# A change to a kernel

A Trainium2 kernel in raw Bass. Each change is traced through the code before it is run; then its result is given, and at the end why.

## The inputs

From the reference program:

~~~python
kernel_name = 'mk_decoder_preln_d1_seqx_r4_f9e012'
~~~

The reference program's inputs, by name, type and shape:

~~~text
x: float32 [1, 2048, 256]
ctx_1024: float32 [1, 1601, 256]
mask_BxSxS2_bf1: bool [1, 2048, 1601]
L0_attn_Wq: float32 [256, 256]
L0_attn_bq: float32 [256]
L0_attn_Wv: float32 [256, 256]
L0_attn_bv: float32 [256]
L0_attn_anomaly_matrix: float32 [256, 256]
L0_xattn_Wq: float32 [256, 256]
L0_xattn_Wkv: float32 [256, 512]
L0_xattn_Wo: float32 [256, 256]
L0_ffn_W1: float32 [4, 256, 1024]
L0_ffn_b1: float32 [4, 1024]
L0_ffn_W2: float32 [4, 1024, 256]
L0_ffn_b2: float32 [4, 256]
L0_ffn_Wg: float32 [256, 4]
L0_ffn_bg: float32 [4]
~~~

## The kernel

This version passes the check below. Parts that the changes do not touch are left out, as marked.

~~~python
from contextlib import ExitStack
import numpy as np
import concourse.bass as bass
from concourse import mybir
ALU = mybir.AluOpType
ACT = mybir.ActivationFunctionType
AX = mybir.AxisListType
F32 = mybir.dt.float32
F32R = mybir.dt.float32r
F16 = mybir.dt.float16
BF16 = mybir.dt.bfloat16
U8 = mybir.dt.uint8
I32 = mybir.dt.int32
U32 = mybir.dt.uint32
P = 128
N = 2048
D = 256
C = D // P
T = N // P
M = 1601
H = 4
HD = D // H
KB = 402
MP = 4 * KB
MC = -(-M // P)
MLAST = M - (MC - 1) * P
NB = N // 512
E = 4
DF = 1024
FC = DF // P
EPS = 1e-5
PAD_BIAS = -3.38e38
MAX_CAP = 3.0e38
MASKED = 3.4e38
REGION = N + P
SPARE = E * REGION
REC = D + 4
BLOCKS = T + E - 1
XROWS = SPARE + E * P
V_TOP = 4096.0
SELF_TOP = 16384.0
P_TOP = 16384.0
XHALF = 2 * 512
RING = 4
NOBODY = 65536.0
WE = 2 * C * DF
NG = -(-MC // 4)
XG = [range(4 * g, min(4 * g + 4, MC)) for g in range(NG)]
BANKS = {("x", 2, 2): 0, ("x", 2, 3): 1, ("xn",): 2, ("x", 3, 0): 0, ("xq",): 2, ("qs",): 2,
# ... lines 50 to 53 left out
def stage_of(use):
    if use[0] in ("s", "sum"):
        return 0
    if use[0] in ("xn", "xq", "qs") or (use[0] == "x" and (use[1] < 2 or use[1:] in ((2, 0), (2, 1)))):
        return 1
    return 2
def build(nc, io):
    with ExitStack() as ctx:
        emit(nc, io, ctx)
def emit(nc, io, ctx):
    def sb(name, shape, dt, on=None):
        return (on or ctx).enter_context(nc.sbuf_tensor(name, shape, dt))
    def sem(name):
        return ctx.enter_context(nc.semaphore(name))
    u_dram = nc.dram_tensor("u_dram", [T, P, 2 * C, P], F32, kind="Internal").ap()
    rows_dram = nc.dram_tensor("rows_dram", [XROWS, REC], F32, kind="Internal").ap()
    w1_dram = nc.dram_tensor("w1_dram", [2, T, P, 512], F32, kind="Internal").ap()
    w2_dram = nc.dram_tensor("w2_dram", [2, T, P, 512], F32, kind="Internal").ap()
    scores = ctx.enter_context(nc.psum_tensor("scores", [P, 4, 512], F32))
    flip = ctx.enter_context(nc.psum_tensor("flip", [P, 3, 512], F32))
    self_out = flip[:, 2, :]
    cross_out = ctx.enter_context(nc.psum_tensor("cross_out", [P, 512], F32))
    ident = sb("ident", [P, P], F32)
    barrier = sb("barrier", [P, 4], F32)
    below = sb("below", [P, P], BF16)
    ones = sb("ones", [P, P], BF16)
# ... lines 80 to 117 left out
    keep = ctx.enter_context(ExitStack())
    keys_self = sb("keys_self", [P, 2, C, N], F32R, keep)
    vals_self = sb("vals_self", [P, T, 2, D], F16, keep)
    exp_self = sb("exp_self", [P, N], F32, keep)
    ps_self = sb("ps_self", [P, 4, 2, 512], F16, keep)
    constants_set = sem("constants_set")
    s_wload = [sem(f"s_wload{i}") for i in range(8)]
    x_rows_loaded = [sem(f"x_rows_loaded{g}") for g in range(4)]
    biases_loaded = sem("biases_loaded")
    pro = ExitStack()
    w_raw = sb("w_raw", [P, 3, C, D], F32, pro)
    w_self = sb("w_self", [P, 3, 2, C, D], F32R, pro)
    x_all = sb("x_all", [P, T, D], F32, pro)
    xt_pro = sb("xt_pro", [P, 2, 2, C, 512], F32R, pro)
    u_out = sb("u_out", [P, 4, 2 * C, P], F32R, pro)
    v_tmp = sb("v_tmp", [P, 2, D], F32, pro)
    v_bound = sb("v_bound", [P, 6], F32, pro)
    bound16 = sb("bound16", [P, 1], BF16, pro)
    stats_pro = sb("stats_pro", [P, T, 6], F32, pro)
    mv_pro = sb("mv_pro", [P, T, 2], F32, pro)
# ... lines 138 to 143 left out
    bq_col = sb("bq_col", [P, C], F32, pro)
# ... lines 145 to 208 left out
    rows_scaled = sem("rows_scaled")
    self_w_hi = sem("self_w_hi")
    self_w_lo = sem("self_w_lo")
    pro_flipped = sem("pro_flipped")
    pro_xt_hi = sem("pro_xt_hi")
    pro_xt_lo = sem("pro_xt_lo")
    pro_q_ready = sem("pro_q_ready")
    pro_q_hi = sem("pro_q_hi")
    pro_q_lo = sem("pro_q_lo")
    pro_u_ready = sem("pro_u_ready")
    u_hi_ready = sem("u_hi_ready")
    u_lo_ready = sem("u_lo_ready")
    u_stored = sem("u_stored")
    pro_v_ready = sem("pro_v_ready")
    pro_v_biased = sem("pro_v_biased")
    pro_v_hi = sem("pro_v_hi")
    bound_step = sem("bound_step")
    bound_summed = sem("bound_summed")
# ... lines 227 to 346 left out
    def bank(use):
        return BANKS[use]
    GROUPS = N // 512
    def value_chunks(n):
        return range(MC * n // (2 * H), MC * (n + 1) // (2 * H))
    block = ctx.enter_context(nc.Block())
    CONSTANTS = 15
    MIDDLE = 5
    def run_pipeline(eng, body, tiles=1):
        for j in (0, 1, 2):
            body(j, j)
        with eng.Fori(3, T - tiles, tiles) as j:
            for n in range(tiles):
                body(j + n, MIDDLE)
        for j in (T - 1, T, T + 1):
            body(j, j)
    def run_blocks(eng, body):
        for b in range(RING + 1):
            body(b, b)
        with eng.Fori(RING + 1, BLOCKS - 1 - RING, RING) as b:
            for n in range(RING):
                body(b + n, RING + 1 + n)
        for b in (BLOCKS - 2, BLOCKS - 1, BLOCKS):
            body(b, b)
# ... lines 371 to 387 left out
        def store_u(g):
            sp.wait_ge(u_lo_ready, C * (g + 1))
            sp.wait_ge(u_hi_ready, C * (g + 1))
            sp.dma_start(u_dram[4 * g:4 * g + 4].rearrange("t p c s -> p t c s"), u_out[:, :, :, :].bitcast(F32)).then_inc(u_stored, 16)
# ... lines 392 to 402 left out
        def loads_a(t):
            sp.dma_start(u_tile[:, :, :].bitcast(F32), u_dram[bass.ds(t, 1), :, :, :].rearrange("a p c s -> p (a c) s")).then_inc(u_loaded, 16)
        def loads_x(t):
            sp.dma_start(x_tile[:, :], io["x"][bass.ds(t * P, P), :]).then_inc(x_loaded, 16)
        def loads_m(t):
            sp.dma_start(mask_tile[:, :], io["mask"][bass.ds(t * P, P), :]).then_inc(mask_loaded, 16)
        w1_pieces = io["W1"].rearrange("e (q r) (s f) -> (e q) (r s) f", q=4, s=2)
        w2_pieces = io["W2"].rearrange("e (q r p) d -> (e q) p r d", q=4, p=P)
        def load_piece(t):
            sp.dma_start(w_piece[:, 0, :].bitcast(F32), w1_pieces[bass.ds(t, 1), :, :].rearrange("a p f -> p (a f)")).then_inc(piece_loaded, 16)
            sp.dma_start(w_piece[:, 1, :].bitcast(F32).rearrange("p (r d) -> p r d", r=2),
                         w2_pieces[bass.ds(t, 1), :, :, :].rearrange("a p r d -> p (a r) d")).then_inc(piece_loaded, 16)
        def keep_piece(t):
            for part, held in ((0, w_high), (1, w_piece)):
                sp.dma_start(w1_dram[part, bass.ds(t, 1), :, :].rearrange("a p f -> p (a f)"), held[:, 0, :].bitcast(F32)).then_inc(piece_kept, 16)
                sp.dma_start(w2_dram[part, bass.ds(t, 1), :, :].rearrange("a p f -> p (a f)"), held[:, 1, :].bitcast(F32)).then_inc(piece_kept, 16)
        regions = rows_dram[0:SPARE, :].rearrange("(e b p) c -> b p e c", e=E, p=P)
        def first_pads():
            sp.dma_start(regions[0, :, :, :], pads[:, :].unsqueeze(1).broadcast_to([P, E, REC])).then_inc(pads_out, 16)
        def pad_block(t):
            sp.wait_ge(pads_out, 16 * t)
            sp.dma_start(regions[bass.ds(t, 1), :, :, :].rearrange("a p e c -> p (a e) c"),
                         pads[:, :].unsqueeze(1).broadcast_to([P, E, REC])).then_inc(pads_out, 16)
# ... lines 426 to 456 left out
        def load_w1(e):
            whole = w1s[:, e * WE:(e + 1) * WE].bitcast(F32).rearrange("p (two c f) -> p two c f", two=2, c=C)
            for part in range(2):
                sp.dma_start(whole[:, part, :, :], w1_parts[part, e, :, :, :].rearrange("c p f -> p c f")).then_inc(w1_loaded, 16)
        def load_w2(e):
            whole = w2s[:, e * WE:(e + 1) * WE].bitcast(F32).rearrange("p (two q f) -> p two q f", two=2, q=4)
            for part in range(2):
                sp.dma_start(whole[:, part, :, :], w2_parts[part, e, :, :, :].rearrange("q p f -> p q f")).then_inc(w2_loaded, 16)
# ... lines 465 to 481 left out
        def load_rows(b, k):
            if k >= 1:
                sp.wait_ge(rows_loaded, 16 * b)
            row = sp.value_load(table[0:1, 0, bass.ds(b, 1)], min_val=0, max_val=XROWS - P)
            sp.dma_start(rows[:, k % RING, :], rows_dram[bass.ds(row, P), :]).then_inc(rows_loaded, 16)
        for b in range(2):
            load_rows(b, b)
        def blocks(b, k):
            if k < BLOCKS - 2:
                if k >= 2:
                    sp.wait_ge(f_base, b - 1)
                    sp.wait_ge(f_who, b - 1)
                load_rows(b + 2, k + 2)
# ... lines 495 to 497 left out
    def _(pool):
# ... lines 499 to 545 left out
        def body(j, k):
# ... lines 547 to 576 left out
            if c:
# ... lines 578 to 580 left out
                pool.wait_ge(token_set, j - 1)
                pool.tensor_scalar(token[:, :], token[:, :], float(P), 1.0, ALU.add, ALU.mult).wait_op(constants_set, CONSTANTS, "sem-ge").then_inc(token_next, 1)
                pool.wait_ge(x2_ready, j - 1)
                pool.wait_ge(dest_ready, j - 1)
                pool.wait_ge(pads_out, 16 * (j - 1))
                pool.indirect_dma_start(out=rows_dram[:, :], out_offset=bass.IndirectOffsetOnAxis(ap=dest_i[:, 0:1], axis=0),
                                        in_=record[:, :], in_offset=None).wait_op(constants_set, CONSTANTS, "sem-ge").then_inc(routed, 16)
        run_pipeline(pool, body)
        last_row = pool.to_reg(N - 1)
        def blocks(b, k):
            def norm(b, k):
                pool.wait_ge(f_eps, b + 1)
                pool.tensor_tensor(rs_f[:, 1:2], rs_f[:, 0:1], minus_half[:, 0:1], ALU.pow).then_inc(f_rstd, 1)
                if k >= RING:
                    pool.wait_ge(f_stored, 16 * (b - RING + 1))
                pool.wait_ge(rows_loaded, 16 * (b + 1))
                pool.tensor_copy(who[:, k % RING, :], rows[:, k % RING, D:D + 1]).wait_op(constants_set, CONSTANTS, "sem-ge").then_inc(f_who, 1)
# ... lines 598 to 613 left out
    def _(pe):
        def three(out, lhs, rhs, first=True, last=True):
            n = 0
            for c in range(C):
                for a, b in ((0, 0), (0, 1), (1, 0)):
                    mm = pe.matmul(out, lhs(a, c), rhs(b, c), start=(n == 0 and first), stop=(n == 3 * C - 1 and last))
                    n += 1
            return mm
        def self_u(g):
            for o in range(C):
                if g == 0:
                    pe.wait_ge(self_w_lo, 3)
                pe.wait_ge(pro_q_lo, C * (g + 1))
                if g:
                    pe.wait_ge(u_lo_ready, C * (g - 1) + o + 1)
                if g == 0 and o == 1:
                    pe.wait_ge(bound_step, 3)
                out = self_out if o == 0 else cross_out
                three(out[:, :], lambda a, c: w_self[:, 2, a, c, o * P:(o + 1) * P],
                      lambda b, c: keys_self[:, b, c, g * 512:(g + 1) * 512]).then_inc(pro_u_ready, 1)
        pe.wait_ge(constants_set, CONSTANTS)
        def flip_x_pro(g):
            for c in range(C):
                if g:
                    pe.wait_ge(rows_scaled, 4 * (g + 1))
                    pe.wait_ge(pro_xt_lo, C * (g - 1) + c + 1)
                for n in range(4):
                    if g == 0:
                        pe.wait_ge(rows_scaled, n + 1)
                    tr = pe.transpose(flip[:, c, n * P:(n + 1) * P], x_all[:, 4 * g + n, c * P:(c + 1) * P], ident[:, :])
                tr.then_inc(pro_flipped, 1)
        flip_x_pro(0)
        for g in range(GROUPS):
            if g == 0:
                pe.wait_ge(self_w_lo, 1)
            pe.wait_ge(pro_xt_lo, C * (g + 1))
            for o in range(C):
                if g:
                    pe.wait_ge(pro_q_lo, C * (g - 1) + o + 1)
                three(scores[:, o, :], lambda a, c: w_self[:, 0, a, c, o * P:(o + 1) * P],
                      lambda b, c: xt_pro[:, g % 2, b, c, :]).then_inc(pro_q_ready, 1)
            if g == 0:
                pe.wait_ge(bound_step, 2)
                pe.matmul(cross_out[:, 0:1], ones[:, :], bound16[:, :], start=True, stop=True).then_inc(bound_summed, 1)
            if g < GROUPS - 1:
                flip_x_pro(g + 1)
            if g == 0:
                pe.wait_ge(self_w_lo, 2)
            for n in range(4):
                if g and n % 2 == 0:
                    pe.wait_ge(pro_v_biased, 4 * (g - 1) + n + 2)
                three(scores[:, 2 + n // 2, (n % 2) * D:(n % 2 + 1) * D] , lambda a, c: xt_pro[:, g % 2, a, c, n * P:(n + 1) * P],
                      lambda b, c: w_self[:, 1, b, c, :]).then_inc(pro_v_ready, 1)
            self_u(g)
        for m in range(MC):
            rows = P if m < MC - 1 else MLAST
            if m == 0:
                pe.wait_ge(cross_w_lo, 2)
            pe.wait_ge(ctx_lo, (m * P + rows - 1) // KB + 1)
            if m >= 2:
                pe.wait_ge(cross_v_copied, m - 1)
            three(flip[0:rows, m % 2, 0:D], lambda a, c: ctx_t[:, a, c, m * P:m * P + rows],
                  lambda b, c: wv_cross[:, b, c, :]).then_inc(cross_v_ready, 1)
        for g in range(4):
            for h in range(H):
                if g:
                    pe.wait_ge(cross_k_lo, H * (g - 1) + h + 1)
                elif h < 2:
                    pe.wait_ge(pro_q_lo, C * GROUPS)
                else:
                    pe.wait_ge(pro_v_biased, 4 * GROUPS)
                three(scores[:, h, 0:KB], lambda a, c: wk_dup[:, a, c, h, :, :],
                      lambda b, c: ctx_t[:, b, c, g * KB:(g + 1) * KB]).then_inc(cross_k_ready, 1)
        pe.wait_ge(cross_k_lo, 4 * H)
        def self_scores(j, k, n):
            if n == 0:
                pe.wait_ge(u_loaded, 16 * (j + 1))
            if k >= 2:
                pe.wait_ge(cross_max_half if n < 2 else cross_max_ready, 4 * (j - 1))
            elif k == 1:
                pe.wait_ge(self_exp, 1 + n // 2)
            three(scores[:, n, :], lambda a, c: u_tile[:, a * C + c, :],
                  lambda b, c: keys_self[:, b, c, n * 512:(n + 1) * 512]).then_inc(scores_ready, 1)
        def self_flip(j, k, g):
            use = ("s", g)
            if g % 2 == 0:
                pe.wait_ge(self_exp, 2 * j + g // 2 + 1)
            for n in range(4):
                m = 4 * g + n
                tr = pe.transpose(flip[:, bank(use), n * P:(n + 1) * P], exp_self[:, m * P:(m + 1) * P], ident[:, :])
            tr.then_inc(self_flipped, 1)
        def self_values(j, k, g):
            pe.wait_ge(self_p_lo, 4 * j + g + 1)
            for n in range(4):
                m = 4 * g + n
                for a, b in ((0, 0), (0, 1), (1, 0)):
                    mm = pe.matmul(self_out[:, 0:D], ps_self[:, g, a, n * P:(n + 1) * P], vals_self[:, m, b, :],
                                   start=(m == 0 and a == 0 and b == 0), stop=(m == T - 1 and a == 1))
            mm.then_inc(self_p_used, 1)
        def cross_scores(j, k, h, half):
            if h == 0 and half == 0:
                pe.wait_ge(qt_ready, j)
            if h == 0 and k < T:
                pe.wait_ge(self_exp, 2 * j + half + 1)
            if h > 0 or k >= T:
                pe.wait_ge(cross_max_ready if half else cross_max_half, 4 * (j - 1) + h)
            for n in (2 * half, 2 * half + 1):
                for part in range(2):
                    mm = pe.matmul(scores[:, n, 0:KB], qt[:, h, :], keys_cross[:, part, h, n * KB:(n + 1) * KB],
                                   start=(part == 0), stop=(part == 1))
            mm.then_inc(cross_scores_ready, 1)
        def cross_flip(j, k, h, g):
            use = ("x", h, g)
            t = j - stage_of(use)
            if g % 2 == 0:
                pe.wait_ge(cross_exp_ready, 8 * t + 2 * h + g // 2 + 1)
            for n, m in enumerate(XG[g]):
                rows = P if m < MC - 1 else MLAST
                tr = pe.transpose(flip[0:rows, bank(use), n * P:(n + 1) * P], exp_cross[:, h % 2, m * P:m * P + rows], ident[:, :])
            tr.then_inc(cross_flipped, 1)
        def cross_values(j, k, h, g):
            t = j - (2 if (h, g) in ((2, 0), (2, 1)) else stage_of(("x", h, g)))
            pe.wait_ge(cross_p_lo, 16 * t + 4 * h + g + 1)
            if h == 0 and g == 0 and k >= 2:
                pe.wait_ge(o_summed, t)
            for n, m in enumerate(XG[g]):
                rows = P if m < MC - 1 else MLAST
                pe.matmul(cross_out[:, h * P:(h + 1) * P], ps_cross[0:rows, g, 0, n * P:(n + 1) * P],
                          vals_cross[0:rows, m, h, :, :], start=(m == 0), stop=False, skip_group_check=True)
                mm = pe.matmul(cross_out[:, h * P:h * P + HD], ps_cross[0:rows, g, 1, n * P:(n + 1) * P],
                               vals_cross[0:rows, m, h, 0, :], start=False, stop=(m == MC - 1), skip_group_check=True)
            mm.then_inc(cross_p_used, 1)
        def small(use, j, k, ready, value, filled, work):
            pe.wait_ge(ready, value)
            work(flip[:, bank(use), :]).then_inc(filled, 1)
        def flip_row(src):
            def work(out):
                for c in range(C):
                    tr = pe.transpose(out[:, c * P:(c + 1) * P], src[:, c * P:(c + 1) * P], ident[:, :])
                return tr
            return work
        def flip_queries(out):
            for h in range(H):
                tr = pe.transpose(out[:, h * P:(h + 1) * P], qs[:, h, :, :].bitcast(F32), ident[:, :])
            return tr
        def gate(out):
            for c in range(C):
                mm = pe.matmul(out[:, 0:E], x3t[:, c, :], wg[:, c, :], start=(c == 0), stop=(c == C - 1))
            return mm
        def rank(out):
            pe.matmul(out[:, 0:E], below[:, :], onehot16[:, :], start=True, stop=True)
            return pe.matmul(out[:, E:2 * E], ones[:, :], onehot16[:, :], start=True, stop=True)
# ... lines 766 to 924 left out
        def warm(count):
            for n in range(count):
                pe.transpose(scores[:, 3, 0:P], ident[:, :], ident[:, :])
# ... lines 928 to 930 left out
        def flip_x(b, k):
            pe.wait_ge(f_xn, b + 1)
            for c in range(C):
                tr = pe.transpose(self_out[:, c * P:(c + 1) * P], xn_f[:, c * P:(c + 1) * P], ident[:, :])
            tr.then_inc(f_x_flipped, 1)
        def blocks(b, k):
            if k == 0:
                flip_x(0, 0)
            if k >= 1:
                for n in range(2):
                    pe.wait_ge(f_gelu, 2 * (b - 1) + n + 1)
                    for c in range(4):
                        f = 4 * n + c
                        tr = pe.transpose(flip[:, n, c * P:(c + 1) * P], hidden[:, f * P:(f + 1) * P], ident[:, :])
                    tr.then_inc(f_h_flipped, 1)
            if k < BLOCKS:
                off = pe.value_load(table[0:1, 3, bass.ds(b, 1)], min_val=0, max_val=(E - 1) * WE)
# ... lines 948 to 951 left out
                for n in range(2):
                    three(scores[:, n, :], lambda a, c: xt_f[:, a, c, :],
                          lambda p, c: w1s[:, bass.ds(off + (p * C + c) * DF + n * 512, 512)]).then_inc(f_h, 1)
            if k < BLOCKS - 1:
                flip_x(b + 1, k + 1)
            if k >= 1:
# ... lines 958 to 962 left out
                for f in range(FC):
                    if f % 4 == 0:
                        pe.wait_ge(f_ht_lo, 2 * (b - 1) + f // 4 + 1)
                    for a, p in ((0, 0), (0, 1), (1, 0)):
                        mm = pe.matmul(cross_out[:, 0:D], ht[:, a, f, :], w2s[:, bass.ds(off2 + (p * FC + f) * D, D)],
                                       start=(f == 0 and a == 0 and p == 0), stop=(f == FC - 1 and a == 1))
                mm.then_inc(f_y, 1)
        run_blocks(pe, blocks)
    @block.scalar
    def _(act):
        def copy(out, in_, **kw):
            return act.activation(out, in_, ACT.Copy, **kw)
        act.wait_ge(self_w_loaded, 16 * 3)
        for n in range(3):
            copy(w_self[:, n, 0, :, :], w_raw[:, n, :, :]).then_inc(self_w_hi, 1)
        def u_hi(g):
            for o in range(C):
                act.wait_ge(pro_u_ready, C * g + o + 1)
                if g:
                    act.wait_ge(u_stored, 16 * g)
                out = self_out if o == 0 else cross_out
                act.activation(u_out[:, :, o, :], out[:, :].rearrange("p (t s) -> p t s", t=4), ACT.Copy,
                               scale=1.0 / 16.0).then_inc(u_hi_ready, 1)
        def xt_hi_pro(g):
            for c in range(C):
                act.wait_ge(pro_flipped, C * g + c + 1)
                if g >= 2:
                    act.wait_ge(pro_v_ready, 4 * (g - 1))
                    act.wait_ge(pro_q_ready, C * (g - 1))
                copy(xt_pro[:, g % 2, 0, c, :], flip[:, c, :]).then_inc(pro_xt_hi, 1)
        xt_hi_pro(0)
        act.wait_ge(biases_loaded, 64)
        for g in range(GROUPS):
            for o in range(C):
                act.wait_ge(pro_q_ready, C * g + o + 1)
                act.activation(keys_self[:, 0, o, g * 512:(g + 1) * 512], scores[:, o, :], ACT.Identity,
                               bias=bq_col[:, o:o + 1]).then_inc(pro_q_hi, 1)
            if g < GROUPS - 1:
                xt_hi_pro(g + 1)
            for n in range(4):
                act.wait_ge(pro_v_biased, 4 * g + n + 1)
                act.wait_ge(self_scale_step, 2)
                act.activation(vals_self[:, 4 * g + n, 0, :], v_tmp[:, n % 2, :], ACT.Copy,
                               scale=self_scale[:, 0:1]).then_inc(pro_v_hi, 1)
            u_hi(g)
            if g == 0:
                act.wait_ge(cross_w_loaded, 64)
                for dup in range(2):
                    copy(wk_dup[:, 0, :, :, dup, :], w2_raw[:, 0, :, :].rearrange("p c (h d) -> p c h d", h=H)).then_inc(cross_w_hi, 1)
                for n, w in ((1, wv_cross), (2, wq_cross), (3, wo_cross)):
                    copy(w[:, 0, :, :], w2_raw[:, n, :, :]).then_inc(cross_w_hi, 1)
            act.wait_ge(ctx_loaded, 16 * (g + 1))
            act.wait_ge(v_scale_step, 1)
            copy(ctx_t[:, 0, :, g * KB:min((g + 1) * KB, M)], ctx_raw[:, :, 0:min(KB, M - g * KB)]).then_inc(ctx_hi, 1)
        for m in range(MC):
            rows = P if m < MC - 1 else MLAST
            act.wait_ge(cross_v_ready, m + 1)
            act.wait_ge(v_pool_step, 1)
            copy(v_f32[0:rows, m, :], flip[0:rows, m % 2, 0:D]).then_inc(cross_v_copied, 1)
        act.wait_ge(u_stored, 16 * GROUPS)
        act.wait_ge(u_lo_ready, C * GROUPS)
        act.wait_ge(pro_v_lo, 4 * GROUPS)
        for g in range(4):
            for h in range(H):
                act.wait_ge(cross_k_ready, H * g + h + 1)
                copy(keys_cross[:, 0, h, g * KB:(g + 1) * KB], scores[:, h, 0:KB]).then_inc(cross_k_hi, 1)
                if g >= 2:
                    for m in value_chunks(H * (g - 2) + h):
                        act.wait_ge(v_scale_step, 4)
                        act.activation(vals_cross[:, m, :, 0, :], v_f32[:, m, :].rearrange("p (h d) -> p h d", h=H), ACT.Copy,
                                       scale=v_scale[:, 0:1]).then_inc(cross_v_hi, 1)
        copy(barrier[:, 0:1], ident[:, 0:1]).then_inc(prologue_done, 1)
        act.wait_ge(prologue_done, 3)
        def piece_high(j):
            act.wait_ge(piece_loaded, 32 * (j + 1))
            copy(w_high[:, :, :], w_piece[:, :, :].bitcast(F32)).then_inc(piece_hi, 1)
        def cross_hi(j, k, h, g):
            use = ("x", h, g)
            t = j - stage_of(use)
            act.wait_ge(cross_flipped, 16 * t + 4 * h + g + 1)
            if h + g + k > 3 + 0:
                pass
            w = len(XG[g]) * P
            rows = P if g < NG - 1 else MLAST
            if not (k == 1 and h == 0):
                act.wait_ge(cross_p_used, 16 * t + 4 * h + g - 3)
            copy(ps_cross[0:rows, g, 0, 0:w], flip[0:rows, bank(use), 0:w]).then_inc(cross_p_hi, 1)
        def self_hi(j, k, g):
            act.wait_ge(self_flipped, 4 * j + g + 1)
            if k >= 1:
                act.wait_ge(self_p_used, 4 * j + g - 3)
            copy(ps_self[:, g, 0, :], flip[:, bank(("s", g)), :], scale=P_TOP).then_inc(self_p_hi, 1)
# ... lines 1055 to 1126 left out
        def self_exps(j, k, half):
            if half == 0:
                act.wait_ge(self_max, j + 1)
                if k >= 1:
                    act.wait_ge(self_p_used, 4 * j)
                    act.wait_ge(x1_ready, j)
            banks = slice(half * NB // 2, (half + 1) * NB // 2)
            act.activation(exp_self[:, half * N // 2:(half + 1) * N // 2].rearrange("p (n s) -> p n s", n=NB // 2),
                           scores[:, banks, :], ACT.Exp, bias=sneg[:, 0:1],
                           accum_out=sden[:, half:half + 1]).then_inc(self_exp, 1)
        def cross_exp(j, k, h, half):
            if half == 0:
                act.wait_ge(cross_max_ready, 4 * (j - 1) + h + 1)
                if h == 0 and k >= 2:
                    act.wait_ge(o_step, 3 * (j - 1))
            cols = slice(XHALF, MP) if half else slice(0, XHALF)
            act.activation(exp_cross[:, h % 2, cols], exp_cross[:, h % 2, cols], ACT.Exp, bias=xneg[:, h % 2, 1:2],
                           scale=-1.0, accum_out=xden[:, half, h:h + 1]).then_inc(cross_exp_ready, 1)
# ... lines 1145 to 1147 left out
        def blocks(b, k):
            def x_hi_f(b):
                act.wait_ge(f_x_flipped, b + 1)
                copy(xt_f[:, 0, :, :], self_out[:, 0:D].rearrange("p (c s) -> p c s", c=C)).then_inc(f_xt_hi, 1)
            def gelu(b, n):
                act.wait_ge(f_bias, 2 * b + n + 1)
                cols = slice(n * 512, (n + 1) * 512)
                act.activation(hidden[:, cols], hidden[:, cols], ACT.Gelu).then_inc(f_gelu, 1)
            if k == 0:
                x_hi_f(0)
            if k >= 1:
                for n in range(2):
                    act.wait_ge(f_h_flipped, 2 * (b - 1) + n + 1)
                    if k >= 2:
                        act.wait_ge(f_y, b - 1)
                    copy(ht[:, 0, 4 * n:4 * n + 4, :], flip[:, n, :].rearrange("p (c s) -> p c s", c=4)).then_inc(f_ht_hi, 1)
            if k < BLOCKS:
                gelu(b, 0)
# ... lines 1166 to 1171 left out
    def _(dve):
        def low(out, full, hi):
            return dve.tensor_tensor(out, full, hi, ALU.subtract)
        def statistics_pro(g):
            tiles = range(4 * g, 4 * g + 4)
            dve.wait_ge(x_rows_loaded[g], 16)
            for t in tiles:
                dve.bn_stats(stats_pro[:, t, :], x_all[:, t, :]).then_inc(pro_stats, 1)
            dve.wait_ge(pro_stats, 8 * g + 4)
            for t in tiles:
                dve.bn_aggr(mv_pro[:, t, :], stats_pro[:, t, :]).then_inc(pro_stats, 1)
            dve.wait_ge(pro_stats, 8 * g + 8)
            dve.tensor_scalar(var_eps[:, 4 * g:4 * g + 4], mv_pro[:, 4 * g:4 * g + 4, 1], EPS, None, ALU.add).then_inc(pro_var_ready, 1)
        def scale_rows(g):
            cols = slice(4 * g, 4 * g + 4)
            dve.wait_ge(pro_powers, 2 * g + 2)
            dve.scalar_tensor_tensor(out=norms[:, cols], in0=rstd_pro[:, cols], scalar=float(D) ** 0.5, in1=std_pro[:, cols],
                                     op0=ALU.mult, op1=ALU.mult).then_inc(norm_step, 1)
            dve.wait_ge(norm_step, 4 * g + 1)
            dve.tensor_scalar(norm_eps[:, cols], norms[:, cols], 1e-9, None, ALU.add).then_inc(norm_step, 1)
            dve.wait_ge(norm_step, 4 * g + 2)
            dve.reciprocal(norm_inv[:, cols], norm_eps[:, cols]).then_inc(norm_step, 1)
            dve.wait_ge(norm_step, 4 * g + 3)
            dve.tensor_tensor(row_scale[:, cols], norm_inv[:, cols], rstd_pro[:, cols], ALU.mult).then_inc(norm_step, 1)
            dve.wait_ge(norm_step, 4 * g + 4)
            for t in range(4 * g, 4 * g + 4):
                dve.tensor_scalar(x_all[:, t, :], x_all[:, t, :], mv_pro[:, t, 0:1], row_scale[:, t:t + 1],
                                  ALU.subtract, ALU.mult).then_inc(rows_scaled, 1)
        def xt_lo_pro(g):
            for c in range(C):
                dve.wait_ge(pro_xt_hi, C * g + c + 1)
                low(xt_pro[:, g % 2, 1, c, :], flip[:, c, :], xt_pro[:, g % 2, 0, c, :].bitcast(F32)).then_inc(pro_xt_lo, 1)
        def u_lo(g):
            for o in range(C):
                dve.wait_ge(u_hi_ready, C * g + o + 1)
                out = self_out if o == 0 else cross_out
                dve.scalar_tensor_tensor(out=u_out[:, :, C + o, :], in0=out[:, :].rearrange("p (t s) -> p t s", t=4),
                                         scalar=1.0 / 16.0, in1=u_out[:, :, o, :].bitcast(F32), op0=ALU.mult,
                                         op1=ALU.subtract).then_inc(u_lo_ready, 1)
        dve.memset(ctx_t[:, :, :, M:MP].bitcast(F32), 0.0).then_inc(v_scale_step, 1)
        statistics_pro(0)
        statistics_pro(1)
        scale_rows(0)
        for n in range(3):
            dve.wait_ge(self_w_hi, n + 1)
            low(w_self[:, n, 1, :, :], w_raw[:, n, :, :], w_self[:, n, 0, :, :].bitcast(F32)).then_inc(self_w_lo, 1)
            if n == 1:
                xt_lo_pro(0)
                dve.tensor_tensor_reduce(v_tmp[:, :, :].rearrange("p c n -> p (c n)"), w_raw[:, 1, :, :].rearrange("p c n -> p (c n)"),
                                         w_raw[:, 1, :, :].rearrange("p c n -> p (c n)"), 1.0, 0.0, ALU.mult, ALU.add,
                                         v_bound[:, 0:1]).then_inc(bound_step, 1)
                scale_rows(1)
                dve.wait_ge(bound_step, 1)
                dve.tensor_scalar(bound16[:, :], v_bound[:, 0:1], 1.02, None, ALU.mult).then_inc(bound_step, 1)
        dve.wait_ge(biases_loaded, 64)
        for g in range(GROUPS):
            for o in range(C):
                dve.wait_ge(pro_q_hi, C * g + o + 1)
                cols = slice(g * 512, (g + 1) * 512)
                dve.scalar_tensor_tensor(out=keys_self[:, 1, o, cols], in0=scores[:, o, :], scalar=bq_col[:, o:o + 1],
                                         in1=keys_self[:, 0, o, cols].bitcast(F32), op0=ALU.add,
                                         op1=ALU.subtract).then_inc(pro_q_lo, 1)
            if g == 0:
                dve.wait_ge(bound_summed, 1)
                dve.tensor_copy(v_bound[:, 1:2], cross_out[:, 0:1]).then_inc(bound_step, 1)
            if g < GROUPS - 1:
                xt_lo_pro(g + 1)
            if g < GROUPS - 2:
                statistics_pro(g + 2)
            if g == 0:
                dve.tensor_reduce(v_bound[:, 3:4], bv_row[:, :], AX.X, ALU.max, apply_absolute_value=True).then_inc(bound_step, 1)
                dve.wait_ge(bound_step, 4)
                dve.wait_ge(bound_rooted, 1)
                dve.tensor_tensor(v_bound[:, 4:5], v_bound[:, 2:3], v_bound[:, 3:4], ALU.add).then_inc(bound_step, 1)
                dve.wait_ge(bound_step, 5)
                dve.tensor_scalar(v_bound[:, 5:6], v_bound[:, 4:5], 1e-30, 1.0 / SELF_TOP, ALU.max, ALU.mult).then_inc(bound_step, 1)
                dve.wait_ge(bound_step, 6)
                dve.reciprocal(self_scale[:, 0:1], v_bound[:, 5:6]).then_inc(self_scale_step, 1)
                dve.tensor_scalar(self_scale[:, 1:2], v_bound[:, 5:6], 1.0 / P_TOP, None, ALU.mult).then_inc(self_scale_step, 1)
                dve.wait_ge(self_scale_step, 2)
            for n in range(4):
                dve.wait_ge(pro_v_ready, 4 * g + n - n % 2 + 2)
                if 4 * g + n >= 2:
                    dve.wait_ge(pro_v_hi, 4 * g + n - 1)
                    dve.wait_ge(pro_v_lo, 4 * g + n - 1)
                dve.tensor_tensor(v_tmp[:, n % 2, :], scores[:, 2 + n // 2, (n % 2) * D:(n % 2 + 1) * D], bv_row[:, :],
                                  ALU.add).then_inc(pro_v_biased, 1)
                if n % 2:
                    for m in (n - 1, n):
                        dve.wait_ge(pro_v_hi, 4 * g + m + 1)
                        dve.wait_ge(pro_v_biased, 4 * g + m + 1)
                        dve.scalar_tensor_tensor(out=vals_self[:, 4 * g + m, 1, :], in0=v_tmp[:, m % 2, :], scalar=self_scale[:, 0:1],
                                                 in1=vals_self[:, 4 * g + m, 0, :], op0=ALU.mult,
                                                 op1=ALU.subtract).then_inc(pro_v_lo, 1)
            if g < GROUPS - 2:
                scale_rows(g + 2)
# ... lines 1268 to 1276 left out
            if g == 1:
                for n, w in ((1, wv_cross), (2, wq_cross), (3, wo_cross)):
                    dve.wait_ge(cross_w_hi, 2 + n)
                    low(w[:, 1, :, :], w2_raw[:, n, :, :], w[:, 0, :, :].bitcast(F32)).then_inc(cross_w_lo, 1)
            dve.wait_ge(ctx_hi, g + 1)
            cols = slice(g * KB, min((g + 1) * KB, M))
            low(ctx_t[:, 1, :, cols], ctx_raw[:, :, 0:min(KB, M - g * KB)], ctx_t[:, 0, :, cols].bitcast(F32)).then_inc(ctx_lo, 1)
        dve.wait_ge(u_stored, 16 * GROUPS)
        for g in range(4):
            for h in range(H):
# ... lines 1287 to 1315 left out
        def cross_lo(j, k, h, g):
            use = ("x", h, g)
            t = j - stage_of(use)
            w = len(XG[g]) * P
            rows = P if g < NG - 1 else MLAST
            dve.wait_ge(cross_p_hi, 16 * t + 4 * h + g + 1)
            low(ps_cross[0:rows, g, 1, 0:w], flip[0:rows, bank(use), 0:w], ps_cross[0:rows, g, 0, 0:w]).then_inc(cross_p_lo, 1)
        def self_lo(j, k, g):
            dve.wait_ge(self_p_hi, 4 * j + g + 1)
            dve.scalar_tensor_tensor(out=ps_self[:, g, 1, :], in0=flip[:, bank(("s", g)), :], scalar=P_TOP,
                                     in1=ps_self[:, g, 0, :], op0=ALU.mult, op1=ALU.subtract).then_inc(self_p_lo, 1)
        def part_max(j, k, n):
            dve.wait_ge(scores_ready, 4 * j + n + 1)
            dve.tensor_reduce(smax[:, n:n + 1], scores[:, n, :], AX.X, ALU.max).then_inc(max_part, 1)
# ... lines 1330 to 1483 left out
            def after(n):
                dve.wait_ge(gate_step, 6 * (j - 2) + n)
# ... lines 1486 to 1507 left out
        def ranks(j, k):
            dve.wait_ge(rank_ready, j - 1)
            dve.tensor_tensor(rank_e[:, :], flip[:, bank(("rank",)), 0:E], seen[:, :], ALU.add).then_inc(rank_added, 1)
            dve.wait_ge(rank_added, j - 1)
            dve.tensor_tensor(seen[:, :], flip[:, bank(("rank",)), E:2 * E], seen[:, :], ALU.add).then_inc(rank_used, 1)
        def destination(j, k):
            dve.tensor_tensor_reduce(gsc[:, 5, :], rank_e[:, :], onehot[:, :], 1.0, 0.0, ALU.mult, ALU.add,
                                     dest[:, 0:1]).then_inc(dest_step, 1)
            dve.wait_ge(dest_step, j - 1)
            if k > 2:
                dve.wait_ge(routed, 16 * (j - 2))
            dve.tensor_copy(dest_i[:, :], dest[:, :]).then_inc(dest_ready, 1)
# ... lines 1520 to 1522 left out
        def step(op):
            steps[0] += 1
            op.then_inc(table_step, 1)
            dve.wait_ge(table_step, steps[0])
# ... lines 1527 to 1561 left out
        def normalise(b, k):
            dve.wait_ge(f_rstd, b + 1)
            if k >= 1:
                dve.wait_ge(f_x_flipped, b)
            dve.tensor_scalar(xn_f[:, :], rows[:, k % RING, 0:D], mv_f[:, 0:1], rs_f[:, 1:2], ALU.subtract,
                              ALU.mult).then_inc(f_xn, 1)
        def blocks(b, k):
            def x_lo_f(b):
                dve.wait_ge(f_xt_hi, b + 1)
                low(xt_f[:, 1, :, :], self_out[:, 0:D].rearrange("p (c s) -> p c s", c=C),
                    xt_f[:, 0, :, :].bitcast(F32)).then_inc(f_xt_lo, 1)
# ... lines 1573 to 1609 left out
def kernel(**inputs):
# ... lines 1611 to 1614 left out
    def array(name):
        return _np.asarray(inputs[name])
# ... lines 1617 to 1637 left out
    for name, a in laid_out.items():
        arrays[name] = _np.ascontiguousarray(a)
        io[name] = nc.dram_tensor(name, arrays[name].shape, _mybir.dt.from_np(arrays[name].dtype), kind="ExternalInput").ap()
    io["out"] = nc.dram_tensor("out", (N, D), F32, kind="ExternalOutput").ap()
# ... lines 1642 to 1645 left out
~~~

## The check

Each version is built for the chip and then run in the instruction-level simulator with its race detector on. The run must end, and the outputs must be finite and agree with the reference within bounds. A version can fail by a data race, a semaphore race, a deadlock, NaN or inf, wrong values, a read of memory that it has not written, or a refusal by the build. The simulator fills memory that was never written with NaN and refuses most reads of bytes that still belong to an earlier tile. The race detector takes semaphore waits and drains, with what follows from them, as order. Queue order serves between TensorE's matmuls and transposes, except in the row-tile case below; on another engine it does not order a compute instruction's write after an earlier compute instruction's read, whatever the distance. It also counts as data races, when nothing orders them, two engines on one PSUM bank and 32-partition quadrant, reads included; two matmuls from different row tiles of one tiling mode into one bank and quadrant; and two Pool instructions in which different Q7 cores both read or both write the same 16 partitions, the cores being counted from each operand's start partition. A wait on an engine's compute instruction covers its earlier compute instructions. Most reads of SBUF or PSUM bytes last written under another tensor's name are refused, padding included.

## Change 1, to the kernel above

~~~diff
--- before.py
+++ after.py
@@ -121,14 +121,14 @@
     exp_self = sb("exp_self", [P, N], F32, keep)
     ps_self = sb("ps_self", [P, 4, 2, 512], F16, keep)
     constants_set = sem("constants_set")
-    s_wload = [sem(f"s_wload{i}") for i in range(8)]
     x_rows_loaded = [sem(f"x_rows_loaded{g}") for g in range(4)]
     biases_loaded = sem("biases_loaded")
     pro = ExitStack()
     w_raw = sb("w_raw", [P, 3, C, D], F32, pro)
     w_self = sb("w_self", [P, 3, 2, C, D], F32R, pro)
     x_all = sb("x_all", [P, T, D], F32, pro)
-    xt_pro = sb("xt_pro", [P, 2, 2, C, 512], F32R, pro)
+    mixed = sb("mixed", [P, 2, 2, C, D], F32R, pro)
+    mixed_bias = sb("mixed_bias", [P, 2, C], F32, pro)
     u_out = sb("u_out", [P, 4, 2 * C, P], F32R, pro)
     v_tmp = sb("v_tmp", [P, 2, D], F32, pro)
     v_bound = sb("v_bound", [P, 6], F32, pro)
@@ -212,9 +212,12 @@
     pro_flipped = sem("pro_flipped")
     pro_xt_hi = sem("pro_xt_hi")
     pro_xt_lo = sem("pro_xt_lo")
-    pro_q_ready = sem("pro_q_ready")
-    pro_q_hi = sem("pro_q_hi")
-    pro_q_lo = sem("pro_q_lo")
+    wq_flipped = sem("wq_flipped")
+    mixed_ready = sem("mixed_ready")
+    mixed_hi = sem("mixed_hi")
+    mixed_lo = sem("mixed_lo")
+    bias_mixed = sem("bias_mixed")
+    mixed_bias_set = sem("mixed_bias_set")
     pro_u_ready = sem("pro_u_ready")
     u_hi_ready = sem("u_hi_ready")
     u_lo_ready = sem("u_lo_ready")
@@ -622,14 +625,14 @@
         def self_u(g):
             for o in range(C):
                 if g == 0:
-                    pe.wait_ge(self_w_lo, 3)
-                pe.wait_ge(pro_q_lo, C * (g + 1))
+                    pe.wait_ge(mixed_lo, 2)
+                    pe.wait_ge(bound_step, 3)
+                    pe.wait_ge(mixed_bias_set, 2)
+                pe.wait_ge(pro_xt_lo, C * (g + 1))
                 if g:
                     pe.wait_ge(u_lo_ready, C * (g - 1) + o + 1)
-                if g == 0 and o == 1:
-                    pe.wait_ge(bound_step, 3)
                 out = self_out if o == 0 else cross_out
-                three(out[:, :], lambda a, c: w_self[:, 2, a, c, o * P:(o + 1) * P],
+                three(out[:, :], lambda a, c: mixed[:, 1, a, c, o * P:(o + 1) * P],
                       lambda b, c: keys_self[:, b, c, g * 512:(g + 1) * 512]).then_inc(pro_u_ready, 1)
         pe.wait_ge(constants_set, CONSTANTS)
         def flip_x_pro(g):
@@ -642,28 +645,56 @@
                         pe.wait_ge(rows_scaled, n + 1)
                     tr = pe.transpose(flip[:, c, n * P:(n + 1) * P], x_all[:, 4 * g + n, c * P:(c + 1) * P], ident[:, :])
                 tr.then_inc(pro_flipped, 1)
+        pe.wait_ge(self_w_loaded, 48)
+        for c in range(C):
+            for o in range(C):
+                tr = pe.transpose(scores[:, 0, o * D + c * P:o * D + (c + 1) * P], w_raw[:, 0, c, o * P:(o + 1) * P], ident[:, :])
+        tr.then_inc(wq_flipped, 1)
         flip_x_pro(0)
-        for g in range(GROUPS):
-            if g == 0:
-                pe.wait_ge(self_w_lo, 1)
-            pe.wait_ge(pro_xt_lo, C * (g + 1))
-            for o in range(C):
-                if g:
-                    pe.wait_ge(pro_q_lo, C * (g - 1) + o + 1)
-                three(scores[:, o, :], lambda a, c: w_self[:, 0, a, c, o * P:(o + 1) * P],
-                      lambda b, c: xt_pro[:, g % 2, b, c, :]).then_inc(pro_q_ready, 1)
-            if g == 0:
-                pe.wait_ge(bound_step, 2)
-                pe.matmul(cross_out[:, 0:1], ones[:, :], bound16[:, :], start=True, stop=True).then_inc(bound_summed, 1)
+        pe.wait_ge(self_w_lo, 2)
+        for o in range(C):
+            mm = three(scores[:, 1, o * D:(o + 1) * D], lambda a, c: w_self[:, 2, a, c, o * P:(o + 1) * P],
+                       lambda b, c: w_self[:, 0, b, c, :])
+        mm.then_inc(mixed_ready, 1)
+        def self_v(g):
+            for n in range(4):
+                if g == 0:
+                    pe.wait_ge(self_w_lo, 3)
+                pe.wait_ge(pro_xt_lo, C * (g + 1))
+                if g and n % 2 == 0:
+                    pe.wait_ge(pro_v_biased, 4 * (g - 1) + n + 2)
+                three(scores[:, 2 + n // 2, (n % 2) * D:(n % 2 + 1) * D],
+                      lambda a, c: keys_self[:, a, c, (4 * g + n) * P:(4 * g + n + 1) * P],
+                      lambda b, c: w_self[:, 1, b, c, :]).then_inc(pro_v_ready, 1)
+        self_v(0)
+        pe.wait_ge(mixed_lo, 1)
+        for o in range(C):
+            mm = three(scores[:, 0, o * D:(o + 1) * D], lambda a, c: mixed[:, 0, a, c, o * P:(o + 1) * P],
+                       lambda b, c: w_self[:, 0, b, c, :])
+        mm.then_inc(mixed_ready, 1)
+        pe.wait_ge(bound_step, 2)
+        pe.matmul(cross_out[:, 0:1], ones[:, :], bound16[:, :], start=True, stop=True).then_inc(bound_summed, 1)
+        pe.wait_ge(biases_loaded, 64)
+        for o in range(C):
+            for c in range(C):
+                mm = pe.matmul(cross_out[:, 8 + o:9 + o], w_raw[:, 2, c, o * P:(o + 1) * P], bq_col[:, c:c + 1],
+                               start=(c == 0), stop=(c == C - 1))
+        mm.then_inc(bias_mixed, 1)
+        flip_x_pro(1)
+        pe.wait_ge(mixed_bias_set, 1)
+        for o in range(C):
+            n = 0
+            for c in range(C):
+                for part in range(2):
+                    mm = pe.matmul(cross_out[:, 16 + o:17 + o], w_self[:, 0, part, c, o * P:(o + 1) * P].bitcast(F32),
+                                   mixed_bias[:, 0, c:c + 1], start=(n == 0), stop=(n == 3))
+                    n += 1
+        mm.then_inc(bias_mixed, 1)
+        self_u(0)
+        for g in range(1, GROUPS):
+            self_v(g)
             if g < GROUPS - 1:
                 flip_x_pro(g + 1)
-            if g == 0:
-                pe.wait_ge(self_w_lo, 2)
-            for n in range(4):
-                if g and n % 2 == 0:
-                    pe.wait_ge(pro_v_biased, 4 * (g - 1) + n + 2)
-                three(scores[:, 2 + n // 2, (n % 2) * D:(n % 2 + 1) * D] , lambda a, c: xt_pro[:, g % 2, a, c, n * P:(n + 1) * P],
-                      lambda b, c: w_self[:, 1, b, c, :]).then_inc(pro_v_ready, 1)
             self_u(g)
         for m in range(MC):
             rows = P if m < MC - 1 else MLAST
@@ -679,7 +710,7 @@
                 if g:
                     pe.wait_ge(cross_k_lo, H * (g - 1) + h + 1)
                 elif h < 2:
-                    pe.wait_ge(pro_q_lo, C * GROUPS)
+                    pe.wait_ge(mixed_lo, 2)
                 else:
                     pe.wait_ge(pro_v_biased, 4 * GROUPS)
                 three(scores[:, h, 0:KB], lambda a, c: wk_dup[:, a, c, h, :, :],
@@ -973,30 +1004,29 @@
         def copy(out, in_, **kw):
             return act.activation(out, in_, ACT.Copy, **kw)
         act.wait_ge(self_w_loaded, 16 * 3)
-        for n in range(3):
-            copy(w_self[:, n, 0, :, :], w_raw[:, n, :, :]).then_inc(self_w_hi, 1)
+        copy(w_self[:, 2, 0, :, :], w_raw[:, 2, :, :]).then_inc(self_w_hi, 1)
+        act.wait_ge(wq_flipped, 1)
+        copy(w_self[:, 0, 0, :, :], scores[:, 0, :].rearrange("p (c n) -> p c n", c=C)).then_inc(self_w_hi, 1)
+        copy(w_self[:, 1, 0, :, :], w_raw[:, 1, :, :]).then_inc(self_w_hi, 1)
         def u_hi(g):
             for o in range(C):
                 act.wait_ge(pro_u_ready, C * g + o + 1)
                 if g:
                     act.wait_ge(u_stored, 16 * g)
                 out = self_out if o == 0 else cross_out
-                act.activation(u_out[:, :, o, :], out[:, :].rearrange("p (t s) -> p t s", t=4), ACT.Copy,
-                               scale=1.0 / 16.0).then_inc(u_hi_ready, 1)
+                act.wait_ge(mixed_bias_set, 2)
+                act.activation(u_out[:, :, o, :], out[:, :].rearrange("p (t s) -> p t s", t=4), ACT.Identity,
+                               bias=mixed_bias[:, 1, o:o + 1]).then_inc(u_hi_ready, 1)
         def xt_hi_pro(g):
             for c in range(C):
                 act.wait_ge(pro_flipped, C * g + c + 1)
-                if g >= 2:
-                    act.wait_ge(pro_v_ready, 4 * (g - 1))
-                    act.wait_ge(pro_q_ready, C * (g - 1))
-                copy(xt_pro[:, g % 2, 0, c, :], flip[:, c, :]).then_inc(pro_xt_hi, 1)
+                copy(keys_self[:, 0, c, g * 512:(g + 1) * 512], flip[:, c, :]).then_inc(pro_xt_hi, 1)
         xt_hi_pro(0)
-        act.wait_ge(biases_loaded, 64)
+        act.wait_ge(mixed_ready, 1)
+        copy(mixed[:, 0, 0, :, :], scores[:, 1, :].rearrange("p (c n) -> p c n", c=C)).then_inc(mixed_hi, 1)
+        act.wait_ge(mixed_ready, 2)
+        copy(mixed[:, 1, 0, :, :], scores[:, 0, :].rearrange("p (c n) -> p c n", c=C), scale=1.0 / 16.0).then_inc(mixed_hi, 1)
         for g in range(GROUPS):
-            for o in range(C):
-                act.wait_ge(pro_q_ready, C * g + o + 1)
-                act.activation(keys_self[:, 0, o, g * 512:(g + 1) * 512], scores[:, o, :], ACT.Identity,
-                               bias=bq_col[:, o:o + 1]).then_inc(pro_q_hi, 1)
             if g < GROUPS - 1:
                 xt_hi_pro(g + 1)
             for n in range(4):
@@ -1200,40 +1230,47 @@
         def xt_lo_pro(g):
             for c in range(C):
                 dve.wait_ge(pro_xt_hi, C * g + c + 1)
-                low(xt_pro[:, g % 2, 1, c, :], flip[:, c, :], xt_pro[:, g % 2, 0, c, :].bitcast(F32)).then_inc(pro_xt_lo, 1)
+                low(keys_self[:, 1, c, g * 512:(g + 1) * 512], flip[:, c, :],
+                    keys_self[:, 0, c, g * 512:(g + 1) * 512].bitcast(F32)).then_inc(pro_xt_lo, 1)
         def u_lo(g):
             for o in range(C):
                 dve.wait_ge(u_hi_ready, C * g + o + 1)
                 out = self_out if o == 0 else cross_out
                 dve.scalar_tensor_tensor(out=u_out[:, :, C + o, :], in0=out[:, :].rearrange("p (t s) -> p t s", t=4),
-                                         scalar=1.0 / 16.0, in1=u_out[:, :, o, :].bitcast(F32), op0=ALU.mult,
+                                         scalar=mixed_bias[:, 1, o:o + 1], in1=u_out[:, :, o, :].bitcast(F32), op0=ALU.add,
                                          op1=ALU.subtract).then_inc(u_lo_ready, 1)
         dve.memset(ctx_t[:, :, :, M:MP].bitcast(F32), 0.0).then_inc(v_scale_step, 1)
         statistics_pro(0)
         statistics_pro(1)
         scale_rows(0)
-        for n in range(3):
-            dve.wait_ge(self_w_hi, n + 1)
-            low(w_self[:, n, 1, :, :], w_raw[:, n, :, :], w_self[:, n, 0, :, :].bitcast(F32)).then_inc(self_w_lo, 1)
-            if n == 1:
-                xt_lo_pro(0)
-                dve.tensor_tensor_reduce(v_tmp[:, :, :].rearrange("p c n -> p (c n)"), w_raw[:, 1, :, :].rearrange("p c n -> p (c n)"),
-                                         w_raw[:, 1, :, :].rearrange("p c n -> p (c n)"), 1.0, 0.0, ALU.mult, ALU.add,
-                                         v_bound[:, 0:1]).then_inc(bound_step, 1)
-                scale_rows(1)
-                dve.wait_ge(bound_step, 1)
-                dve.tensor_scalar(bound16[:, :], v_bound[:, 0:1], 1.02, None, ALU.mult).then_inc(bound_step, 1)
+        dve.wait_ge(self_w_hi, 1)
+        low(w_self[:, 2, 1, :, :], w_raw[:, 2, :, :], w_self[:, 2, 0, :, :].bitcast(F32)).then_inc(self_w_lo, 1)
+        dve.wait_ge(self_w_hi, 2)
+        low(w_self[:, 0, 1, :, :], scores[:, 0, :].rearrange("p (c n) -> p c n", c=C),
+            w_self[:, 0, 0, :, :].bitcast(F32)).then_inc(self_w_lo, 1)
+        xt_lo_pro(0)
+        dve.wait_ge(self_w_hi, 3)
+        low(w_self[:, 1, 1, :, :], w_raw[:, 1, :, :], w_self[:, 1, 0, :, :].bitcast(F32)).then_inc(self_w_lo, 1)
+        dve.wait_ge(mixed_hi, 1)
+        low(mixed[:, 0, 1, :, :], scores[:, 1, :].rearrange("p (c n) -> p c n", c=C),
+            mixed[:, 0, 0, :, :].bitcast(F32)).then_inc(mixed_lo, 1)
+        dve.tensor_tensor_reduce(v_tmp[:, :, :].rearrange("p c n -> p (c n)"), w_raw[:, 1, :, :].rearrange("p c n -> p (c n)"),
+                                 w_raw[:, 1, :, :].rearrange("p c n -> p (c n)"), 1.0, 0.0, ALU.mult, ALU.add,
+                                 v_bound[:, 0:1]).then_inc(bound_step, 1)
+        scale_rows(1)
+        dve.wait_ge(bound_step, 1)
+        dve.tensor_scalar(bound16[:, :], v_bound[:, 0:1], 1.02, None, ALU.mult).then_inc(bound_step, 1)
+        dve.wait_ge(mixed_hi, 2)
+        dve.scalar_tensor_tensor(out=mixed[:, 1, 1, :, :], in0=scores[:, 0, :].rearrange("p (c n) -> p c n", c=C), scalar=1.0 / 16.0,
+                                 in1=mixed[:, 1, 0, :, :].bitcast(F32), op0=ALU.mult, op1=ALU.subtract).then_inc(mixed_lo, 1)
+        dve.wait_ge(bias_mixed, 1)
+        dve.tensor_copy(mixed_bias[:, 0, :], cross_out[:, 8:8 + C]).then_inc(mixed_bias_set, 1)
+        dve.wait_ge(bound_summed, 1)
+        dve.tensor_copy(v_bound[:, 1:2], cross_out[:, 0:1]).then_inc(bound_step, 1)
+        dve.wait_ge(bias_mixed, 2)
+        dve.tensor_scalar(mixed_bias[:, 1, :], cross_out[:, 16:16 + C], 1.0 / 16.0, None, ALU.mult).then_inc(mixed_bias_set, 1)
         dve.wait_ge(biases_loaded, 64)
         for g in range(GROUPS):
-            for o in range(C):
-                dve.wait_ge(pro_q_hi, C * g + o + 1)
-                cols = slice(g * 512, (g + 1) * 512)
-                dve.scalar_tensor_tensor(out=keys_self[:, 1, o, cols], in0=scores[:, o, :], scalar=bq_col[:, o:o + 1],
-                                         in1=keys_self[:, 0, o, cols].bitcast(F32), op0=ALU.add,
-                                         op1=ALU.subtract).then_inc(pro_q_lo, 1)
-            if g == 0:
-                dve.wait_ge(bound_summed, 1)
-                dve.tensor_copy(v_bound[:, 1:2], cross_out[:, 0:1]).then_inc(bound_step, 1)
             if g < GROUPS - 1:
                 xt_lo_pro(g + 1)
             if g < GROUPS - 2:
~~~

### Trace

1. Hunks in order.
- Declarations: `s_wload` and `xt_pro` (16384 B per partition) go; `mixed` (8192 B) and `mixed_bias` (16 B) come.
- Semaphores: `pro_q_*` go; `wq_flipped`, `mixed_ready/hi/lo`, `bias_mixed`, `mixed_bias_set` come.
- `self_u`: new waits, with `mixed[:, 1]` as stationary operand.
- PE prologue: weight flip into scores bank 0, product into bank 1, `self_v`, second product into bank 0, three small results in `cross_out`, then the group loop.
- Cross keys: `pro_q_lo` becomes `mixed_lo`.
- ACT: new order of weight copies, `keys_self` written from `flip`, `mixed` hi parts, bias in `u_hi`.
- DVE: matching lo parts, `mixed_bias` and `v_bound` copies out of `cross_out`.

2. Space falls by 16384 - 8208 = 8176 B in the prologue pool. Are removed names still used? The printed lines show no use of `s_wload`, `xt_pro` or `pro_q_*` left; lines 145 to 208 and others are left out. Nothing follows from them.

3. Is the algebra the same? Before, `keys_self` held q = Wq x + bq and u was W2 applied to q, over 16. The score was u_i . q_j. Now `keys_self` holds x_j, and u must become Wq u. The four transposes put Wq with its output index on partitions: `scores[:, 0, o * D + c * P:...]` from `w_raw[:, 0, c, o * P:...]`. The first product sums over q and gives [k, xin]; the second sums over k and gives [xin, xin']. `self_u` sums over xin. The bias goes through `w_raw[:, 2]` and then through `w_self[:, 0]`, which is again the right contraction. The dropped term u_i . bq is constant along a score row, and softmax cancels it. The factor 1/16 is applied once to `mixed[:, 1]` and once to `mixed_bias[:, 1]`. Values agree.

4. Startup order on scores bank 0. PE transposes write it and increment `wq_flipped`. ACT waits `wq_flipped` 1 and copies, raising `self_w_hi` to 2. DVE waits `self_w_hi` 2, subtracts and raises `self_w_lo` to 2. The PE's second product into bank 0 comes after `pe.wait_ge(self_w_lo, 2)`, so both readers are done. Its readers are ACT after `mixed_ready` 2 and DVE after `mixed_hi` 2; the next PE write there waits `mixed_lo` 2. Bank 0 is ordered.

5. Bank 1: PE, then ACT (`mixed_ready` 1), then DVE (`mixed_hi` 1). The next PE use is the cross keys at h = 1, in order behind the h = 0 wait on `mixed_lo` 2. Banks 2 and 3 belong to `self_v`. For g = 0 both pieces of a bank are written before DVE's wait of 4g + n - n % 2 + 2 passes: n = 0 and 1 need 2, n = 2 and 3 need 4. For g = 1 the PE waits `pro_v_biased` 2 and then 4; for g = 3 it waits 10 and then 12. This matches the reads.

6. Can the startup deadlock? ACT's second copy needs only the PE's weight flip, which needs `self_w_loaded`. DVE reaches `self_w_lo` 2, then `xt_lo_pro(0)` needs ACT's `xt_hi_pro(0)`, which needs `flip_x_pro(0)`, which needs `rows_scaled` 4. That was issued by `scale_rows(0)` beforehand. PE's `self_v(0)` needs `self_w_lo` 3 and `pro_xt_lo` 2; DVE gives both. `mixed_lo` 1 follows `mixed_hi` 1. `bound_step` 2 follows `scale_rows(1)`. `mixed_hi` 2 needs `mixed_ready` 2, already issued by PE. No cycle appears.

7. Later trips: `flip_x_pro(1)` waits `rows_scaled` 8 and `pro_xt_lo` 1 and 2, available. At g = 1 PE runs `self_v(1)` with `pro_xt_lo` 4 (DVE trip 0) and `pro_v_biased` 2 and 4 (DVE trip 0), then `flip_x_pro(2)` with `rows_scaled` 12 from trip 0's `scale_rows(2)`. The last, g = 3, needs `pro_xt_lo` 8 from DVE trip 2. The place of `u_lo` is in left-out lines; no deadlock is visible.

8. Now bank 7, `cross_out`, in the prologue. PE writes: column 0 (`bound_summed`), columns 8 and 9 (`bias_mixed` 1), columns 16 and 17 (`bias_mixed` 2), and later all of it in `self_u`. DVE reads: columns 8 and 9 (`mixed_bias_set` 1), column 0 (`bound_step` 3), columns 16 and 17 (`mixed_bias_set` 2). Could the PE write columns 8 and 9 while DVE reads column 0? DVE first waits `bias_mixed` 1 for its earlier copy, which the PE's last write there raises. That pair is ordered.

9. Do the writes of columns 16 and 17 meet the read of column 0? The PE side is `flip_x_pro(1)`, `pe.wait_ge(mixed_bias_set, 1)`, then four matmuls per column into `cross_out[:, 16 + o:17 + o]`. DVE's side is `dve.tensor_copy(mixed_bias[:, 0, :], cross_out[:, 8:8 + C]).then_inc(mixed_bias_set, 1)`, then `dve.wait_ge(bound_summed, 1)` (already 1), then `dve.tensor_copy(v_bound[:, 1:2], cross_out[:, 0:1]).then_inc(bound_step, 1)`. The wait for `mixed_bias_set` 1 covers that copy and DVE's earlier instructions. It does not cover the later copy of column 0.

10. Is there another edge? `pe.wait_ge(bound_step, 3)` stands in `self_u(0)`, after these matmuls on the PE queue. `bias_mixed` 2 is waited by DVE only after the column-0 copy. `flip_x_pro(1)` comes before the wait on `mixed_bias_set`, and its own waits were met earlier on DVE. So nothing orders the column-0 read with the PE writes, in either direction. Both touch bank 7 in all four quadrants. The Trainium skill's PSUM page says any pairing of two engines on one bank and quadrant collides, even at disjoint columns, and asks for guarding by bank. The check counts this as a data race. In time, too, DVE's read comes directly after the increment that releases the PE.

11. Remaining places. `self_u(0)` waits `mixed_lo` 2, `bound_step` 3 and `mixed_bias_set` 2, so its writes to banks 6 and 7 follow all DVE reads. `u_hi`'s bias pointer is covered by `mixed_bias_set` 2, and `u_lo`'s by `u_hi_ready`, which follows it. `low` on `w_self[:, 0]` takes one PSUM and one SBUF input, legal for VectorE. The plain fp32 matmuls take both operands as F32, `w_self` by `.bitcast(F32)`. `keys_self` groups are written once each, so the dropped `xt_pro` reuse waits have no successor to guard.

12. Weighing: algebra, startup order and group loop hold. The one fault is the column-0 read of bank 7 by VectorE against the PE matmuls into columns 16 and 17, unordered on every schedule, met in the prologue before any output exists. The forecast is a data race of the PSUM-bank kind.

Verdict before the run: it fails with a data race (chance of passing: 4 in 100).

### Result

The version failed with a data race.

~~~text
PsumBankConflict: PSUM bank conflict (core 0): PE WRITE(cross_out) and the earlier DVE READ(cross_out) both use PSUM bank 7, partitions 0-31, and nothing orders them: the earlier instruction is DVE instruction #47 and engine PE is only synchronized with DVE instructions through #46.
Prior Instruction I-7517 : DVE TensorCopy wait:S[bound_summed]>=1 out=[dt.float32@v_bound_set+1:[[6, 128], [1, 1]]] in=[dt.float32@cross_out_set:[[512, 128], [1, 1]]]  update:S[bound_step]++1
Current Instruction I-914 :  PE Matmult wait:S[mixed_bias_set]>=1 out=[dt.float32@cross_out_set+16:[[512, 128], [1, 1]]] in=[dt.float32@mixed_bias_set:[[4, 128], [1, 1]], dt.float32@w_self_set:[[3072, 128], [1, 128]]] start_tensor_calc=True stop_tensor_calc=False tile_size=(128, 128) tile_position=(0, 0) 
~~~

## Trying a fix

Steps 9 and 10 found it: I-7517 is the `v_bound` copy, DVE #47, and I-914 the first matmul into `cross_out` column 16, synchronized only through #46. The PE needs `bound_step` 3 beforehand; swapping DVE's copies would expose columns 8 and 9.

~~~diff
--- before.py
+++ after.py
@@ -683,4 +683,5 @@
         flip_x_pro(1)
         pe.wait_ge(mixed_bias_set, 1)
+        pe.wait_ge(bound_step, 3)
         for o in range(C):
             n = 0
~~~

`bound_step` reaches 3 only at the column-0 copy, so both DVE reads of bank 7 precede the matmuls into columns 16 and 17. That copy needs only `bound_summed` 1 and `bias_mixed` 1, already issued, so no cycle arises; increment 4 follows `bias_mixed` 2 and thus the new wait. The remaining risk is a fault hidden behind this one, in left-out lines or in the rounding of the mixed weights. A pass is likely. Chance of passing: 86 in 100.

The patched version passed the check.

The run confirms that the added wait on `bound_step` 3 cures the fault; the patched version was not run on a chip. "swapping DVE's copies would expose columns 8 and 9" fails if both copies stay below `dve.wait_ge(bias_mixed, 1)`: with column 0 read first, `mixed_bias_set` 1 would cover both reads. That other mend was not run.

## Why change 1 failed

The rule in the check, and on the Trainium skill's PSUM page, goes by bank and 32-partition quadrant, not by column. A wait on one VectorE compute instruction covers that instruction and the earlier compute ones, never a later read. Before the change, after the `bound_summed` matmul itself, the next PE write to `cross_out` was `self_u(0)` at `o == 1`, behind its own wait on `bound_step` 3.

On a chip. A result can be wrong when the two overlap: the PSUM page reports `PSUM_COLLISION` and wrong data for a TensorE write against a VectorE read of one bank and quadrant, disjoint columns included. This kernel on a chip is not run.

The trace in hindsight. The forecast was right. Steps 9 and 10 decided it, and both hold. One slip in step 3: with q = Wq x + bq, "u must become Wq u" is wrong. The old u has to be multiplied by the transposed Wq, which is what the two products supply, so the conclusion that the values agree is not touched. The patched version differs from the failing one only by the added wait, so its pass settles the doubts about values, deadlock and the left-out `u_lo` calls as far as the simulator goes. Steps 2 and 7 said where lines were left out.

To carry over. When new matmuls write other columns of a PSUM bank and quadrant that VectorE or ScalarE also reads, check that each of those reads is ordered before or after the matmuls. A wait covers the compute instruction that raises the count and the earlier compute instructions on its engine, so an earlier copy's increment alone leaves later reads of the bank uncovered.
